# A change to a kernel

A Trainium2 kernel in raw Bass. Each change is traced through the code before it is run; then its result is given, and at the end why.

## The inputs

From the reference program:

~~~python
kernel_name = 'mk_xattn_ffn_d1_seqx_r4_9c4b88'
~~~

The reference program's inputs, by name, type and shape:

~~~text
x: float32 [2, 1024, 256]
ctx_1024: float32 [2, 77, 256]
L0_xattn_q_w: float32 [256, 256]
L0_xattn_q_b: float32 [256]
L0_xattn_kv_w: float32 [512, 256]
L0_xattn_kv_b: float32 [512]
L0_xattn_qn_w: float32 [16]
L0_xattn_qn_b: float32 [16]
L0_xattn_kn_w: float32 [16]
L0_xattn_kn_b: float32 [16]
L0_xattn_out_w: float32 [256, 256]
L0_xattn_out_b: float32 [256]
L0_ffn_gate_w: float32 [256, 8]
L0_ffn_w1: float32 [8, 256, 1024]
L0_ffn_b1: float32 [8, 1024]
L0_ffn_w2: float32 [8, 1024, 256]
L0_ffn_b2: float32 [8, 256]
~~~

## The kernel

This version passes the check below. Parts that the changes do not touch are left out, as marked.

~~~python
from contextlib import ExitStack
import concourse.bass as bass
from concourse import mybir
F32 = mybir.dt.float32
BF16 = mybir.dt.bfloat16
I32 = mybir.dt.int32
ALU = mybir.AluOpType
ACT = mybir.ActivationFunctionType
AX = mybir.AxisListType
P = 128
BATCH, SEQ, D = 2, 1024, 256
KEYS = 77
HEADS, HD = 16, 16
EXPERTS, FF = 8, 1024
KEY_TURNS = [(b, lo, hi) for b in range(BATCH) for lo, hi in ((0, 6), (6, 12), (12, HEADS))]
TOKENS = BATCH * SEQ
TILES = TOKENS // P
PAIRS = TILES // 2
PAIRS_B = PAIRS // BATCH
KD = D // P
KF = FF // P
BLOCKS = 2 * TOKENS // P + EXPERTS - 1
SLOTS = (EXPERTS - 1) * TOKENS + BLOCKS * P
ROWS = TOKENS + P
LN_EPS, HEAD_EPS = 1e-5, 1e-6
FRONT_STEPS = 22
ROTATE_STEPS = 6
NORM_STEPS = 4
OUTPUT_STEPS = 2
TAIL_STEPS = 4
ROUTE_STEPS = 18
BLOCK_STEPS = 2
KEY_PARTS = (1, 2, 3, 1, 2, 1)
PRODUCTS = len(KEY_PARTS)
STACK = PRODUCTS * HD
TURN_HEADS = 4
TURNS = HEADS // TURN_HEADS
W1_RING = 3
class Steps:
    def __init__(self, eng, sem, base=0):
        self.eng, self.sem, self.base, self.n = eng, sem, base, 0
    def __call__(self, ins):
        ins.then_inc(self.sem, 1)
        self.n += 1
    def sync(self):
        self.eng.wait_ge(self.sem, self.base + self.n)
def xattn_moe_kernel(nc, x, ctx_in, wqT, q_b, wkvT, kv_b, qn_w, qn_b, kn_w, kn_b, woT, out_b,
# ... lines 48 to 51 left out
    slot_table = nc.dram_tensor("slot_table", (SLOTS, 2), I32).ap()
    xn2_rows = nc.dram_tensor("xn2_rows", (ROWS, D), F32).ap()
    acc_rows = nc.dram_tensor("acc_rows", (ROWS, D), F32).ap()
    with ExitStack() as ctx:
        def sb(name, shape, dt=F32):
            return ctx.enter_context(nc.sbuf_tensor(name, shape, dt))
        def sem(name):
            return ctx.enter_context(nc.semaphore(name))
        banks = [ctx.enter_context(nc.psum_tensor(f"bank{n}", [P, 512], F32)) for n in range(8)]
        front_bank, tail_bank = banks[0], banks[1]
        cT_banks, kv_banks = banks[6:8], banks[2:4]
        key_banks = banks[4:8] + [banks[1], banks[2]]
# ... lines 64 to 66 left out
        max_ring = banks[3:6]
        route_bank = banks[2]
        hT_banks, y_bank, xg_bank = banks[6:8], banks[2], banks[0]
        ident, identb = sb("ident", [P, P]), sb("identb", [P, P], BF16)
# ... lines 71 to 77 left out
        blockid = sb("blockid", [1, BLOCKS])
        wq, wo = sb("wq", [P, KD, D]), sb("wo", [P, KD, D])
        bq, bo = sb("bq", [P, D]), sb("bo", [P, D])
        gw = sb("gw", [P, KD, EXPERTS])
        w1b = sb("w1b", [P, W1_RING, KD, FF])
        w2s = sb("w2s", [P, EXPERTS * KF, D])
# ... lines 84 to 101 left out
        bst, bst2 = sb("bst", [P, 2, 2, 8]), sb("bst2", [P, 2, 2, 8])
# ... lines 103 to 118 left out
        on = sb("on", [P, 2, D])
        oTs = sb("oTs", [P, 2, KD, P])
        xn2 = sb("xn2", [P, 2, D])
        xn2Ts = sb("xn2Ts", [P, 2, KD, P])
        lsub, pg = sb("lsub", [P, 2, EXPERTS]), sb("pg", [P, 2, EXPERTS])
        ahead_of = sb("ahead_of", [P, 2, EXPERTS, 2 * EXPERTS])[:]
# ... lines 125 to 147 left out
        names = """const_in rope_in wq_in wkv_in wo_in hw_in ctx_in x_first x_rest b1_in w2_in b2_in
# ... lines 149 to 152 left out
            s_done max_done m2_ready mT_done mTs_ready
            st_done exp_done pv_done o_ready oT_done oTs_ready a_done x1_ready xn2_ready xn2_stored
            acc_stored xn2T_done xn2Ts_ready logits_done lsub_ready gexp_done mask_ready rank_done
            slots_ready padded scattered entries_written cum_ready count_done meta_steps meta_ready
            table_in idx_ready gathered xgT_done xgTs_ready hT_done hbT_ready
# ... lines 158 to 160 left out
        def settled(eng):
            eng.sem_inc(s["paced"], 1)
        def steps(eng, step):
            step(-1, 0, front=True, ahead=True)
            step(0, 0, front=True, back=True, ahead=True)
            step(1, 0, front=True, back=True, tail=True, ahead=True)
            with eng.Fori(2, PAIRS_B) as i:
                step(i, 0, front=True, back=True, tail=True, route=True, ahead=True)
            with eng.Fori(PAIRS_B, PAIRS - 2) as i:
                step(i, 1, front=True, back=True, tail=True, route=True, ahead=True)
            step(PAIRS - 2, 1, front=True, back=True, tail=True, route=True)
            step(PAIRS - 1, 1, back=True, tail=True, route=True)
            step(PAIRS, 1, tail=True, route=True)
            step(PAIRS + 1, 1, route=True)
        w1_v = w1.rearrange("e (k p) f -> p (e k) f", p=P)
        block = ctx.enter_context(nc.Block())
        @block.sync
        def _(sp):
# ... lines 179 to 192 left out
            sp.dma_start(xall[:, 2:TILES, :], x_v[:, 2:TILES, :]).then_inc(s["x_rest"], 16)
            sp.dma_start(wo[:], woT.rearrange("(k p) n -> p k n", p=P)).then_inc(s["wo_in"], 16)
            sp.dma_start(bo[:], out_b.partition_broadcast(P)).then_inc(s["wo_in"], 16)
            sp.dma_start(gw[:], gate_w.rearrange("(k p) n -> p k n", p=P)).then_inc(s["wo_in"], 16)
            sp.dma_start(upper[:], c_upper).then_inc(s["wo_in"], 16)
            sp.dma_start(tokens[:], c_tokens).then_inc(s["wo_in"], 16)
# ... lines 199 to 209 left out
            sp.dma_start(b2s[:], b2.partition_broadcast(P)).then_inc(s["b2_in"], 16)
            def step(i, b, front=False, back=False, tail=False, route=False, ahead=False):
                t = i - 1
                if tail:
                    sp.wait_ge(s["x1_ready"], 2 * t + 2)
                    sp.dma_start(
                        acc_rows[0:TOKENS, :].rearrange("(t p) d -> p t d", p=P)[:, bass.ds(2 * t, 2), :],
                        xall[:, bass.ds(2 * t, 2), :]).then_inc(s["acc_stored"], 16)
                    sp.wait_ge(s["xn2_ready"], t + 1)
                    sp.dma_start(
                        xn2_rows[0:TOKENS, :].rearrange("(t p) d -> p t d", p=P)[:, bass.ds(2 * t, 2), :],
                        xn2[:]).then_inc(s["xn2_stored"], 16)
            steps(sp, step)
            def w1_load(n, place):
                e = sp.value_load(meta[0:1, 0, bass.ds(n, 1)], min_val=0, max_val=EXPERTS - 1)
                sp.dma_start(w1b[:, place, :, :], w1_v[:, bass.ds(KD * e, KD), :]).then_inc(w1_in[place], 16)
            def table_load(n):
                start = sp.value_load(meta[0:1, 1, bass.ds(n, 1)], min_val=0, max_val=SLOTS - P)
                sp.dma_start(table[:, bass.ds(n, 1), :],
                             slot_table[bass.ds(start, P), :].rearrange("p (a c) -> p a c", a=1)
                             ).then_inc(s["table_in"], 16)
                sp.wait_ge(s["table_in"], 16 * n + 16)
                settled(sp)
# ... lines 233 to 252 left out
        def _(pool):
            def normalised(which, n, buf, dst, ready):
# ... lines 255 to 258 left out
                if which == "x1":
                    pool.wait_ge(s["xn2_stored"], 16 * n + 16)
                    if not (isinstance(n, int) and n == 0):
                        pool.wait_ge(s["xn2T_done"], n)
                settled(pool)
                nc.gpsimd.tensor_tensor(dst[:], xall[:, bass.ds(2 * n, 2), :],
# ... lines 265 to 287 left out
            def bias_rows(n):
                pool.wait_ge(s["xn_ready"], n + 1)
                settled(pool)
                xs = xall[:, bass.ds(2 * n, 2), :]
                nc.gpsimd.tensor_tensor(xs, xs, bo[:].unsqueeze(1).to_broadcast([P, 2, D]), ALU.add
                                        ).then_inc(s["biased"], 1)
            def scatter(t):
                pool.wait_ge(s["slots_ready"], t + 1)
                settled(pool)
                for j in range(2):
                    for k in range(2):
                        nc.gpsimd.indirect_dma_start(
                            slot_table, bass.IndirectOffsetOnAxis(ap=slots[:, j, k:k + 1], axis=0),
                            entry[:, j, k, :], None).then_inc(s["scattered"], 16)
                pool.wait_ge(s["scattered"], 64 * t + 64)
                pool.sem_inc(s["entries_written"], 1)
            def step(i, front=False, route=False, written=False, ahead=False):
                if front:
                    rotate(i + 1)
                if route:
                    normalised("x1", i - 2, bst2, xn2, "xn2_ready")
                if written:
                    scatter(i - 3)
                if ahead:
                    normalised("x", i + 2, bst, xn, "xn_ready")
                    bias_rows(i + 2)
            nc.gpsimd.memset(power[:], -0.5).then_inc(s["power_ready"], 1)
            pool.wait_ge(s["power_ready"], 1)
            normalised("x", 0, bst, xn, "xn_ready")
            pool.wait_ge(s["padded"], 16)
            pool.sem_inc(s["entries_written"], 1)
            pool.wait_ge(s["x_rest"], 16)
            pool.wait_ge(s["wo_in"], 16 * 9)
            pool.wait_ge(s["tables_ready"], 1)
            bias_rows(0)
            step(-1, front=True, ahead=True)
            step(0, front=True, ahead=True)
            step(1, front=True, ahead=True)
            step(2, front=True, route=True, ahead=True)
            with pool.Fori(3, PAIRS - 2) as i:
                step(i, front=True, route=True, written=True, ahead=True)
            step(PAIRS - 2, front=True, route=True, written=True)
            step(PAIRS - 1, route=True, written=True)
            step(PAIRS, route=True, written=True)
            step(PAIRS + 1, route=True, written=True)
            step(PAIRS + 2, written=True)
            def gather(n):
                pool.wait_ge(s["table_in"], 16 * n + 16)
                settled(pool)
                nc.gpsimd.tensor_copy(gidx[:], table[:, bass.ds(n, 1), 0]).then_inc(s["idx_ready"], 1)
                pool.wait_ge(s["idx_ready"], n + 1)
                settled(pool)
                nc.gpsimd.indirect_dma_start(
                    xg, None, xn2_rows, bass.IndirectOffsetOnAxis(ap=gidx[:, 0:1], axis=0)
                ).then_inc(s["gathered"], 16)
            def add_back(n):
                settled(pool)
                nc.gpsimd.indirect_dma_start(
                    acc_rows, bass.IndirectOffsetOnAxis(ap=sidx[:, 0:1], axis=0), ys, None,
                    compute_op=ALU.add).then_inc(s["added"], 16)
            pool.wait_ge(s["xn2_stored"], 16 + 16 * PAIRS)
            pool.wait_ge(s["acc_stored"], 16 + 16 * PAIRS)
            gather(0)
            for n in range(1, 3):
                pool.wait_ge(s["xgT_done"], n)
                gather(n)
            with pool.Fori(0, BLOCKS - 3) as n:
                pool.wait_ge(s["xgT_done"], n + 3)
                gather(n + 3)
                pool.wait_ge(s["y_ready"], n + 1)
                add_back(n)
            for n in range(BLOCKS - 3, BLOCKS):
                pool.wait_ge(s["y_ready"], n + 1)
                add_back(n)
        @block.scalar
        def _(act):
            def bank_to(buf, bank):
                return nc.scalar.copy(buf[:].rearrange("p a b n -> p (a b n)"), bank[:])
            def rows_turned(f):
                act.wait_ge(s["xT_done"], f + 1)
                bank_to(xnTs, front_bank).then_inc(s["xnTs_ready"], 1)
            for b in range(BATCH):
                act.wait_ge(s["cT_done"], b + 1)
                nc.scalar.copy(cT[b], cT_banks[b][:, 0:KD * KEYS].rearrange("p (k n) -> p k n", k=KD)
                               ).then_inc(s["cTs_ready"], 1)
            for b in range(BATCH):
                act.wait_ge(s["kc_ready"], b + 1)
                nc.scalar.activation(ksq[b], kc[b], ACT.Square).then_inc(s["ksq_done"], 1)
            rows_turned(0)
            for n, (b, lo, hi) in enumerate(KEY_TURNS):
                act.wait_ge(s["kT_done"], n + 1)
                nc.scalar.copy(kT[b][:, lo:hi, :],
                               key_banks[n][0:STACK, :].bitcast(BF16)[:, 0:(hi - lo) * P]
                               .rearrange("p (h n) -> p h n", n=P)[:, :, 0:KEYS]).then_inc(s["kT_ready"], 1)
            def exp(i, g):
                act.wait_ge(s["st_done"], 8 * i + g + 1)
                nc.scalar.activation(probs[0:KEYS, 2 * g:2 * g + 2, :],
                                     score_banks[g % 2][0:KEYS, :].rearrange("p (a n) -> p a n", a=2),
                                     ACT.Exp).then_inc(s["exp_done"], 1)
            def step(i, b, front=False, back=False, tail=False, route=False, ahead=False):
                f, t, r = i + 1, i - 1, i - 2
                if front:
                    act.wait_ge(s["qc_ready"], f + 1)
                    nc.scalar.activation(qs[:], qc[:], ACT.Square).then_inc(s["qsq_done"], 1)
                if back:
                    exp(i, 0)
                    exp(i, 1)
                if tail:
                    act.wait_ge(s["oT_done"], t + 1)
                    bank_to(oTs, tail_bank).then_inc(s["oTs_ready"], 1)
                if back:
                    exp(i, 2)
                if route:
                    act.wait_ge(s["xn2T_done"], r + 1)
                    bank_to(xn2Ts, tail_bank if front else front_bank).then_inc(s["xn2Ts_ready"], 1)
                if back:
                    exp(i, 3)
                    exp(i, 4)
                if back:
                    exp(i, 5)
                    exp(i, 6)
                    exp(i, 7)
                if front:
                    act.wait_ge(s["qr_ready"], 2 * f + 2)
                    q4 = qr[:].rearrange("p a (h d) -> p (a h) d", d=HD)
                    for k in (1, 2):
                        nc.scalar.copy(qparts[:, :, :, k, :].rearrange("p a h d -> p (a h) d"), q4
                                       ).then_inc(s["qcopy_done"], 1)
                    act.wait_ge(s["q2_ready"], f + 1)
                    nc.scalar.copy(qparts[:, :, :, 4, :], qparts[:, :, :, 3, :]).then_inc(s["qcopy_done"], 1)
                    for n in range(TURNS):
                        act.wait_ge(s["qT_done"], TURNS * f + n + 1)
                        nc.scalar.copy(
                            qTs[:, TURN_HEADS * n:TURN_HEADS * (n + 1), :].rearrange("p h n -> p (h n)"),
                            turn_banks[n][0:STACK, :].bitcast(BF16)).then_inc(s["qTs_ready"], 1)
                if ahead:
                    rows_turned(i + 2)
                if route:
                    act.wait_ge(s["lsub_ready"], r + 1)
                    nc.scalar.activation(pg[:], lsub[:], ACT.Exp).then_inc(s["gexp_done"], 1)
                if front:
                    act.wait_ge(s["mT_done"], f + 1)
                    nc.scalar.copy(mTs[:], mT_bank[0:2 * HEADS, 0:P].bitcast(BF16)
                                   ).then_inc(s["mTs_ready"], 1)
            steps(act, step)
            def gelu(n):
                for a in range(2):
                    act.wait_ge(s["hbT_ready"], 2 * n + a + 1)
                    nc.scalar.activation(hTs[:, 4 * a:4 * a + 4, :], hbT[:, 4 * a:4 * a + 4, :],
                                         ACT.Gelu).then_inc(s["gelu_done"], 1)
            gelu(0)
            with act.Fori(1, BLOCKS) as n:
                act.wait_ge(s["y_done"], n)
                gelu(n)
        @block.tensor
        def _(pe):
            mm = nc.tensor.matmul
            pe.wait_ge(s["ctx_in"], 32)
            pe.wait_ge(s["const_in"], 32)
            for b in range(BATCH):
                for k in range(KD):
                    last = nc.tensor.transpose(cT_banks[b][:, k * KEYS:(k + 1) * KEYS],
                                               cin[b][:, k * P:(k + 1) * P], ident[0:KEYS, 0:KEYS])
                last.then_inc(s["cT_done"], 1)
            pe.wait_ge(s["prep"], 2)
            for b in range(BATCH):
                pe.wait_ge(s["cTs_ready"], b + 1)
                for k in range(KD):
                    last = mm(kv_banks[b][0:KEYS, :], cT[b][:, k, :], wkv[:, k, :], start=k == 0, stop=k == KD - 1)
                last.then_inc(s["kv_done"], 1)
            def scores(i, b, g):
                if g == 0:
                    pe.wait_ge(s["mTs_ready"], i + 1)
                if not (isinstance(i, int) and i == 0 and g < 2):
                    pe.wait_ge(s["exp_done"], 8 * i + g - 1)
                for a in range(2):
                    h = 2 * g + a
                    to = score_banks[g % 2][0:KEYS, a * 2 * P:(a + 1) * 2 * P]
                    mm(to, kT[b][:, h, :], qTs[:, h, :], start=True, stop=False)
                    last = mm(to, sel[:, h, :], mTs[:], start=False, stop=True)
                last.then_inc(s["st_done"], 1)
            def values(i, b, g):
                pe.wait_ge(s["exp_done"], 8 * i + g + 1)
                if g == 0 and not (isinstance(i, int) and i == 0):
                    pe.wait_ge(s["o_ready"], 2 * i)
                for j in range(2):
                    for h in (2 * g, 2 * g + 1):
                        last = mm(pv_banks[j][:, h * (HD + 1):(h + 1) * (HD + 1)],
                                  probs[0:KEYS, h, j * P:(j + 1) * P], vaug[b][:, h, :],
                                  start=True, stop=True)
                last.then_inc(s["pv_done"], 1)
            def query_turn(f, n, back):
                if n == 0:
                    pe.wait_ge(s["qparts_ready"], f + 1)
                if n == 3:
                    pe.wait_ge(s["qTs_ready"], TURNS * f + 1)
                if back and n in (1, 2):
                    pe.wait_ge(s["exp_done"], 8 * (f - 1) + 6 + n)
                for a in range(TURN_HEADS):
                    for j in range(2):
                        at = (2 * a + j) * P
                        last = nc.tensor.transpose(
                            turn_banks[n][0:STACK, :].bitcast(BF16)[:, at:at + P],
                            qparts[:, j, TURN_HEADS * n + a, :, :].rearrange("p t d -> p (t d)"), identb[:])
                last.then_inc(s["qT_done"], 1)
            def maxima(f, j):
                kb = k_of(f)
                for n in range(TURNS):
                    if j == 0:
                        pe.wait_ge(s["qTs_ready"], TURNS * f + n + 1)
                    if not (isinstance(f, int) and f == 0 and 4 * j + n < 3):
                        pe.wait_ge(s["max_done"], 8 * f + 4 * j + n - 2)
                    for a in range(TURN_HEADS):
                        h = TURN_HEADS * n + a
                        last = mm(max_ring[(4 * j + n) % 3][:, a * KEYS:(a + 1) * KEYS], qTs[:, h, j * P:(j + 1) * P],
                                  kb[:, h, :], start=True, stop=True)
                    last.then_inc(s["s_done"], 1)
            front_batch = [0]
            def k_of(f):
                return kT[front_batch[0]]
            def transposes(bank, src):
                for j in range(2):
                    for k in range(KD):
                        at = (KD * j + k) * P
                        last = nc.tensor.transpose(bank[:, at:at + P], src[:, j, k * P:(k + 1) * P], ident[:])
                return last
            def project(bank, lhs, w, n):
                for j in range(2):
                    for k in range(KD):
                        last = mm(bank[:, j * n:(j + 1) * n], lhs[:, j, k, :], w[:, k, :],
                                  start=k == 0, stop=k == KD - 1)
                return last
            def step(i, b, front=False, back=False, tail=False, route=False, ahead=False):
                f, t, r = i + 1, i - 1, i - 2
                if back:
                    scores(i, b, 0)
                    scores(i, b, 1)
                if tail:
                    pe.wait_ge(s["o_ready"], 2 * t + 2)
                    if not (isinstance(t, int) and t == 0):
                        pe.wait_ge(s["x1_ready"], 2 * t)
                    transposes(tail_bank, on).then_inc(s["oT_done"], 1)
                if back:
                    scores(i, b, 2)
                if tail:
                    pe.wait_ge(s["oTs_ready"], t + 1)
                if back:
                    values(i, b, 0)
                if route:
                    pe.wait_ge(s["xn2_ready"], r + 1)
                    transposes(tail_bank if front else front_bank, xn2).then_inc(s["xn2T_done"], 1)
                if tail and not front:
                    project(tail_bank, oTs, wo, D).then_inc(s["a_done"], 1)
                if back:
                    scores(i, b, 3)
                    scores(i, b, 4)
                if route:
                    pe.wait_ge(s["xn2Ts_ready"], r + 1)
                    if not (isinstance(r, int) and r == 0):
                        pe.wait_ge(s["slots_ready"], r)
                    project(route_bank, xn2Ts, gw, EXPERTS).then_inc(s["logits_done"], 1)
                if tail and front:
                    project(tail_bank, oTs, wo, D).then_inc(s["a_done"], 1)
                if back:
                    values(i, b, 1)
                    scores(i, b, 5)
                    scores(i, b, 6)
                    values(i, b, 2)
                    scores(i, b, 7)
                    values(i, b, 3)
                if back:
                    values(i, b, 4)
                if front:
                    query_turn(f, 0, back)
                    query_turn(f, 1, back)
                    query_turn(f, 2, back)
                if front:
                    query_turn(f, 3, back)
                if back:
                    values(i, b, 5)
                if front:
                    maxima(f, 0)
                if ahead:
                    pe.wait_ge(s["xn_ready"], f + 2)
                    transposes(front_bank, xn).then_inc(s["xT_done"], 1)
                if front:
                    maxima(f, 1)
                if route:
                    pe.wait_ge(s["mask_ready"], r + 1)
                    for j in range(2):
                        to = route_bank[:, (2 + j) * EXPERTS:(3 + j) * EXPERTS]
                        mm(to, upper[:, 0, :], mask[:, j, :], start=True, stop=False)
                        last = mm(to, upper[:, 1, :], cum[:, j, :], start=False, stop=True)
                    last.then_inc(s["rank_done"], 1)
                if ahead:
                    pe.wait_ge(s["xnTs_ready"], f + 2)
                    project(front_bank, xnTs, wq, D).then_inc(s["q_done"], 1)
                if front:
                    pe.wait_ge(s["m2_ready"], f + 1)
                    for j in range(2):
                        last = nc.tensor.transpose(
                            mT_bank[0:2 * HEADS, j * P // 2:(j + 1) * P // 2].bitcast(BF16),
                            m2[:, j, :, :].rearrange("p a h -> p (a h)"), identb[:])
                    last.then_inc(s["mT_done"], 1)
                if back:
                    values(i, b, 6)
                    values(i, b, 7)
            pe.wait_ge(s["xn_ready"], 1)
            transposes(front_bank, xn).then_inc(s["xT_done"], 1)
            pe.wait_ge(s["prep"], 3)
            pe.wait_ge(s["xnTs_ready"], 1)
            project(front_bank, xnTs, wq, D).then_inc(s["q_done"], 1)
            pe.wait_ge(s["kparts_ready"], 1)
            pe.wait_ge(s["vaug_ready"], BATCH)
            pe.wait_ge(s["wo_in"], 16 * 9)
            for n, (b, lo, hi) in enumerate(KEY_TURNS):
                for h in range(lo, hi):
                    last = nc.tensor.transpose(
                        key_banks[n][0:STACK, :].bitcast(BF16)[:, (h - lo) * P:(h - lo) * P + KEYS],
                        kparts[b][:, h, :, :].rearrange("p t d -> p (t d)"), identb[0:KEYS, 0:KEYS])
                last.then_inc(s["kT_done"], 1)
            pe.wait_ge(s["kT_ready"], len(KEY_TURNS))
            pe.wait_ge(s["wo_in"], 16 * 9)
            step(-1, 0, front=True, ahead=True)
            step(0, 0, front=True, back=True, ahead=True)
            step(1, 0, front=True, back=True, tail=True, ahead=True)
            step(2, 0, front=True, back=True, tail=True, route=True, ahead=True)
            front_batch[0] = 1
            step(3, 0, front=True, back=True, tail=True, route=True, ahead=True)
            with pe.Fori(PAIRS_B, PAIRS - 2) as i:
                step(i, 1, front=True, back=True, tail=True, route=True, ahead=True)
            step(PAIRS - 2, 1, front=True, back=True, tail=True, route=True)
            step(PAIRS - 1, 1, back=True, tail=True, route=True)
            step(PAIRS, 1, tail=True, route=True)
            step(PAIRS + 1, 1, route=True)
            pe.wait_ge(s["cum_ready"], 1)
            mm(tail_bank[:, 128:128 + EXPERTS], upper[:, 1, :], cum[:, 2, :], start=True, stop=True
               ).then_inc(s["count_done"], 1)
            def xg_turn(n):
                pe.wait_ge(s["gathered"], 16 * n + 16)
                for k in range(KD):
                    last = nc.tensor.transpose(xg_bank[:, k * P:(k + 1) * P], xg[:, k * P:(k + 1) * P], ident[:])
                last.then_inc(s["xgT_done"], 1)
            def expert_of(n):
                return pe.value_load(meta[0:1, 0, bass.ds(n, 1)], min_val=0, max_val=EXPERTS - 1)
            def up(n, m, place):
                pe.wait_ge(w1_in[place], 16 * m + 16)
                pe.wait_ge(s["xgTs_ready"], n + 1)
                for j in range(KF):
                    if j % 4 == 0 and not (isinstance(n, int) and n == 0):
                        pe.wait_ge(s["hbT_ready"], 2 * n + j // 4 - 1)
                    for k in range(KD):
                        last = mm(hT_banks[j // 4][:, (j % 4) * P:(j % 4 + 1) * P],
                                  w1b[:, place, k, j * P:(j + 1) * P], xgTs[:, k, :],
                                  start=k == 0, stop=k == KD - 1)
                    if j % 4 == 3:
                        last.then_inc(s["hT_done"], 1)
            def down(n, e):
                if not (isinstance(n, int) and n == 0):
                    pe.wait_ge(s["yb_ready"], n)
                for j in range(KF):
                    if j % 4 == 0:
                        pe.wait_ge(s["gelu_done"], 2 * n + j // 4 + 1)
                    last = mm(y_bank[:, 0:D], hTs[:, j, :],
                              w2s[:, bass.ds(KF * e + j, 1), :].rearrange("p a d -> p (a d)"),
                              start=j == 0, stop=j == KF - 1)
                last.then_inc(s["y_done"], 1)
# ... lines 655 to 660 left out
            def blocks(m):
                for j in range(W1_RING):
                    n = W1_RING * m + j
                    e = expert_of(n)
                    up(n + 1, m + (j + 1) // W1_RING, (j + 1) % W1_RING)
                    xg_turn(n + 2)
                    down(n, e)
# ... lines 668 to 678 left out
        def _(dve):
            v = nc.vector
            prep = Steps(dve, s["meta_steps"])
            def centre(w, sums):
                w3 = w.rearrange("p (h d) -> p h d", d=HD)
                prep(v.tensor_reduce(sums, w3, AX.X, ALU.add))
                prep.sync()
                return v.scalar_tensor_tensor(
                    out=w3, in0=sums.unsqueeze(2).to_broadcast(w3.shape), scalar=-1.0 / HD,
                    in1=w3, op0=ALU.mult, op1=ALU.add)
            def spreads(c, src, bst, which):
                for j in range(2):
                    c(v.bn_stats(bst[:, j, 0, 0:6], src(j)))
                c.sync()
                settled(dve)
                for j in range(2):
                    c(v.bn_aggr(bst[:, j, 1, 0:2], bst[:, j, 0, 0:6]))
                c.sync()
                v.tensor_scalar(bst[:, :, 1, 2:3], bst[:, :, 1, 1:2], LN_EPS, None, ALU.add
                                ).then_inc(s[which + "var_ready"], 1)
            def norm_front(c, f):
                spreads(c, lambda j: xall[:, bass.ds(2 * f + j, 1), :].rearrange("p a d -> p (a d)"), bst, "x")
            def biased_query(f):
                dve.wait_ge(s["q_done"], f + 1)
                v.tensor_tensor(qc[:], front_bank[:].rearrange("p (a n) -> p a n", a=2),
                                bq[:].unsqueeze(1).to_broadcast([P, 2, D]), ALU.add).then_inc(s["qc_ready"], 1)
            def query(f, c):
                dve.wait_ge(s["qsq_done"], f + 1)
                c(v.tensor_reduce(qrs[:], qs[:].rearrange("p a (h d) -> p (a h) d", d=HD), AX.X, ALU.add))
                c.sync()
                c(v.tensor_scalar(qrs[:], qrs[:], 1.0 / HD, HEAD_EPS, ALU.mult, ALU.add))
                c.sync()
                y, h = root[:, 0, :], root[:, 1, :]
                c(v.tensor_scalar(h.bitcast(I32), qrs[:].bitcast(I32), 1, None, ALU.arith_shift_right))
                c.sync()
                c(v.tensor_scalar(y.bitcast(I32), h.bitcast(I32), -1.0, float(0x5F3759DF), ALU.mult, ALU.add))
                c.sync()
                for n in range(3):
                    c(v.tensor_tensor(h, y, y, ALU.mult))
                    c.sync()
                    c(v.scalar_tensor_tensor(out=h, in0=h, scalar=-0.5, in1=qrs[:], op0=ALU.mult, op1=ALU.mult))
                    c.sync()
                    c(v.scalar_tensor_tensor(out=y, in0=h, scalar=1.5, in1=y, op0=ALU.add, op1=ALU.mult))
                    c.sync()
                dve.wait_ge(s["rotated"], f + 1)
                q3 = qr[:].rearrange("p a (h d) -> p (a h) d", d=HD)
                c(v.tensor_tensor(q3, q3, y.unsqueeze(2).to_broadcast(q3.shape), ALU.mult))
                c.sync()
                for j in range(2):
                    q3 = qr[:, j, :].rearrange("p (h d) -> p h d", d=HD)
                    v.tensor_tensor(q3, q3, ropeb[:, bass.ds(2 * f + j, 1), :].to_broadcast([P, HEADS, HD]),
                                    ALU.add).then_inc(s["qr_ready"], 1)
                dve.wait_ge(s["qr_ready"], 2 * f + 2)
                q4 = qr[:].rearrange("p a (h d) -> p a h d", d=HD)
                rest = qc[:].rearrange("p a (h d) -> p a h d", d=HD)
                c(v.tensor_copy(qparts[:, :, :, 0, :], q4))
                c.sync()
                c(v.tensor_tensor(rest, q4, qparts[:, :, :, 0, :], ALU.subtract))
                c.sync()
                v.tensor_copy(qparts[:, :, :, 3, :], rest).then_inc(s["q2_ready"], 1)
                dve.wait_ge(s["q2_ready"], f + 1)
                c(v.tensor_tensor(qparts[:, :, :, 5, :], rest, qparts[:, :, :, 3, :], ALU.subtract))
                c.sync()
                dve.wait_ge(s["qcopy_done"], 3 * f + 3)
                v.memset(gs[:, 3, :], 0.0).then_inc(s["qparts_ready"], 1)
            def maxima(f, j):
                for n in range(4):
                    dve.wait_ge(s["s_done"], 8 * f + 4 * j + n + 1)
                    v.tensor_reduce(mx[:, j, 4 * n:4 * n + 4],
                                    max_ring[(4 * j + n) % 3][:, 0:4 * KEYS].rearrange("p (h n) -> p h n", n=KEYS),
                                    AX.X, ALU.max).then_inc(s["max_done"], 1)
            def split_max(f, c):
                dve.wait_ge(s["max_done"], 8 * f + 8)
                c(v.tensor_copy(m2[:, :, 0, :], mx[:]))
                c.sync()
                v.tensor_tensor(m2[:, :, 1, :], mx[:], m2[:, :, 0, :], ALU.subtract).then_inc(s["m2_ready"], 1)
            def output(t, c):
                dve.wait_ge(s["pv_done"], 8 * t + 8)
                for j in range(2):
                    o3 = pv_banks[j][:, 0:HEADS * (HD + 1)].rearrange("p (h d) -> p h d", d=HD + 1)
                    c(v.reciprocal(rden[:, j, :].unsqueeze(2), o3[:, :, HD:HD + 1]))
                c.sync()
                for j in range(2):
                    o3 = pv_banks[j][:, 0:HEADS * (HD + 1)].rearrange("p (h d) -> p h d", d=HD + 1)
                    v.tensor_tensor(on[:, j, :].rearrange("p (h d) -> p h d", d=HD), o3[:, :, 0:HD],
                                    rden[:, j, :].unsqueeze(2).to_broadcast([P, HEADS, HD]), ALU.mult
                                    ).then_inc(s["o_ready"], 1)
            def residual(t, c):
                dve.wait_ge(s["a_done"], t + 1)
                dve.wait_ge(s["biased"], t + 1)
                for j in range(2):
                    xj = xall[:, bass.ds(2 * t + j, 1), :].rearrange("p a d -> p (a d)")
                    v.tensor_tensor(xj, xj, tail_bank[:, j * D:(j + 1) * D], ALU.add).then_inc(s["x1_ready"], 1)
                dve.wait_ge(s["x1_ready"], 2 * t + 2)
                settled(dve)
                spreads(c, lambda j: xall[:, bass.ds(2 * t + j, 1), :].rearrange("p a d -> p (a d)"), bst2, "x1")
            def logits_of():
                return route_bank[:, 0:2 * EXPERTS].rearrange("p (a e) -> p a e", a=2)
            def spread(ap):
                return ap.unsqueeze(2).to_broadcast([P, 2, EXPERTS])
            def choose(t, c):
                dve.wait_ge(s["logits_done"], t + 1)
                c(v.tensor_reduce(gs[:, 0, :], logits_of(), AX.X, ALU.max))
                c.sync()
                v.tensor_tensor(lsub[:], logits_of(), spread(gs[:, 0, :]), ALU.subtract
                                ).then_inc(s["lsub_ready"], 1)
                dve.wait_ge(s["lsub_ready"], t + 1)
                pairs = [P, 2, EXPERTS, EXPERTS]
                for k, op in enumerate((ALU.is_ge, ALU.is_gt)):
                    c(v.tensor_tensor(ahead_of[:, :, :, k * EXPERTS:(k + 1) * EXPERTS],
                                      lsub[:].unsqueeze(2).to_broadcast(pairs),
                                      lsub[:].unsqueeze(3).to_broadcast(pairs), op))
                c.sync()
                flat = ahead_of.rearrange("p a e n -> p a (e n)")
                order = expert[:, 2:2 + 2 * EXPERTS, :].rearrange("p a e -> p (a e)")
                c(v.tensor_tensor(flat, flat, order.unsqueeze(1).to_broadcast([P, 2, 2 * EXPERTS * EXPERTS]),
                                  ALU.mult))
                c.sync()
                c(v.tensor_reduce(rank[:], ahead_of, AX.X, ALU.add))
                c.sync()
                for k in range(2):
                    c(v.tensor_scalar(onehot[:, :, k, :], rank[:], float(k), None, ALU.is_equal))
                c(v.tensor_copy(cum[:, 0, :], cum[:, 2, :]))
                c.sync()
                c(v.tensor_tensor(mask[:], onehot[:, :, 0, :], onehot[:, :, 1, :], ALU.add))
                c.sync()
                c(v.tensor_tensor(cum[:, 1, :], cum[:, 0, :], mask[:, 0, :], ALU.add))
                c.sync()
                v.tensor_tensor(cum[:, 2, :], cum[:, 1, :], mask[:, 1, :], ALU.add
                                ).then_inc(s["mask_ready"], 1)
            def slot_entries(t, c):
                dve.wait_ge(s["gexp_done"], t + 1)
                c(v.tensor_tensor(posk[:], onehot[:], pg[:].unsqueeze(2).to_broadcast([P, 2, 2, EXPERTS]),
                                  ALU.mult))
                c.sync()
                c(v.tensor_reduce(top[:], posk[:], AX.X, ALU.add))
                c.sync()
                c(v.tensor_reduce(gs[:, 1, :], top[:], AX.X, ALU.add))
                c.sync()
                c(v.reciprocal(gs[:, 2, :], gs[:, 1, :]))
                c.sync()
                dve.wait_ge(s["rank_done"], t + 1)
                dve.wait_ge(s["entries_written"], t + 1)
                c(v.tensor_tensor(pos[:], route_bank[:, 2 * EXPERTS:4 * EXPERTS].rearrange("p (a e) -> p a e", a=2),
                                  expert[:, 1:2, :].to_broadcast([P, 2, EXPERTS]), ALU.add))
                c(v.tensor_tensor(entry[:].bitcast(F32)[:, :, :, 1], top[:],
                                  gs[:, 2, :].unsqueeze(2).to_broadcast([P, 2, 2]), ALU.mult))
                c(v.tensor_copy(entry[:, :, :, 0],
                                tokens[:, bass.ds(2 * t, 2)].unsqueeze(2).to_broadcast([P, 2, 2])))
                c.sync()
                c(v.tensor_tensor(posk[:], onehot[:], pos[:].unsqueeze(2).to_broadcast([P, 2, 2, EXPERTS]), ALU.mult))
                c.sync()
                with nc.allow_low_precision(reason="a sum of one whole number and zeros"):
                    v.tensor_reduce(slots[:], posk[:], AX.X, ALU.add).then_inc(s["slots_ready"], 1)
            def step(i, b, front=False, back=False, tail=False, route=False, ahead=False):
                f, t = i + 1, i - 1
                r = i - 2
                cf = Steps(dve, s["front_steps"], NORM_STEPS + FRONT_STEPS * f)
                co = Steps(dve, s["output_steps"], OUTPUT_STEPS * i)
                ct = Steps(dve, s["tail_steps"], TAIL_STEPS * t)
                cr = Steps(dve, s["route_steps"], ROUTE_STEPS * r)
                if tail and not back:
                    residual(t, ct)
                if front:
                    query(f, cf)
                if ahead:
                    norm_front(cf, f + 1)
                if route:
                    choose(r, cr)
                if front:
                    maxima(f, 0)
                    maxima(f, 1)
# ... lines 851 to 857 left out
                if back:
                    output(i, co)
                if tail and back:
                    residual(t, ct)
                if tail:
                    assert ct.n == TAIL_STEPS, ct.n
            v.memset(on[:, 0, :], 0.0).then_inc(s["prep"], 1)
# ... lines 865 to 957 left out
            m = Steps(dve, s["meta_steps"], prep_steps)
            m(v.tensor_scalar(nblki[:, 0, :], tail_bank[0:1, 128:128 + EXPERTS], float(P - 1), None, ALU.add))
            m.sync()
            m(v.tensor_scalar(nblki[:, 1, :], nblki[:, 0, :], P.bit_length() - 1, None, ALU.arith_shift_right))
# ... lines 962 to 984 left out
            def turned(n):
                dve.wait_ge(s["xgT_done"], n + 1)
                v.tensor_copy(xgTs.rearrange("p k n -> p (k n)"), xg_bank[:, 0:D]).then_inc(s["xgTs_ready"], 1)
            def expert_of(n):
                return dve.value_load(meta[0:1, 0, bass.ds(n, 1)], min_val=0, max_val=EXPERTS - 1)
            def bias(n, e):
                for a in range(2):
                    dve.wait_ge(s["hT_done"], 2 * n + a + 1)
                    if not (isinstance(n, int) and n == 0):
                        dve.wait_ge(s["gelu_done"], 2 * n + a - 1)
                    v.tensor_tensor(hbT[:, 4 * a:4 * a + 4, :], hT_banks[a][:].rearrange("p (j n) -> p j n", n=P),
                                    b1s[:, bass.ds(KF * e + 4 * a, 4)].unsqueeze(2).to_broadcast([P, 4, P]),
                                    ALU.add).then_inc(s["hbT_ready"], 1)
            def result(n, e):
                c = Steps(dve, s["block_steps"], BLOCK_STEPS * n)
                dve.wait_ge(s["y_done"], n + 1)
                v.tensor_tensor(yb, y_bank[:, 0:D], b2s[:, bass.ds(e, 1), :].rearrange("p a d -> p (a d)"),
                                ALU.add).then_inc(s["yb_ready"], 1)
                if not (isinstance(n, int) and n == 0):
                    dve.wait_ge(s["added"], 16 * n)
                c(v.tensor_copy(sidx[:], table[:, bass.ds(n, 1), 0]))
# ... lines 1006 to 1028 left out
def kernel(x, ctx_1024, L0_xattn_q_w, L0_xattn_q_b, L0_xattn_kv_w, L0_xattn_kv_b, L0_xattn_qn_w,
# ... lines 1030 to 1045 left out
    before = np.zeros((P, 2, P), bf16)
# ... lines 1047 to 1055 left out
    arrays = [x, ctx_1024, np.transpose(L0_xattn_q_w), L0_xattn_q_b, np.transpose(L0_xattn_kv_w),
# ... lines 1057 to 1060 left out
              np.tile(cos, (BATCH, 1)).astype(np.float32), np.tile(sin, (BATCH, 1)).astype(np.float32),
# ... lines 1062 to 1065 left out
    for n, a in enumerate(arrays):
        a = np.ascontiguousarray(a)
        given[f"in_{n}"] = a
        args.append(nc.dram_tensor(f"in_{n}", a.shape, mybir.dt.from_np(a.dtype), kind="ExternalInput").ap())
    args.append(nc.dram_tensor("out_0", (BATCH, SEQ, D), F32, kind="ExternalOutput").ap())
# ... lines 1071 to 1074 left out
~~~

## The check

Each version is built for the chip and then run in the instruction-level simulator with its race detector on. The run must end, and the outputs must be finite and agree with the reference within bounds. A version can fail by a data race, a semaphore race, a deadlock, NaN or inf, wrong values, a read of memory that it has not written, or a refusal by the build. The simulator fills memory that was never written with NaN and refuses most reads of bytes that still belong to an earlier tile. The race detector takes semaphore waits and drains, with what follows from them, as order. Queue order serves between TensorE's matmuls and transposes, except in the row-tile case below; on another engine it does not order a compute instruction's write after an earlier compute instruction's read, whatever the distance. It also counts as data races, when nothing orders them, two engines on one PSUM bank and 32-partition quadrant, reads included; two matmuls from different row tiles of one tiling mode into one bank and quadrant; and two Pool instructions in which different Q7 cores both read or both write the same 16 partitions, the cores being counted from each operand's start partition. A wait on an engine's compute instruction covers its earlier compute instructions. Most reads of SBUF or PSUM bytes last written under another tensor's name are refused, padding included.

## Change 1, to the kernel above

~~~diff
--- before.py
+++ after.py
@@ -390,23 +390,17 @@
                     act.wait_ge(s["qc_ready"], f + 1)
                     nc.scalar.activation(qs[:], qc[:], ACT.Square).then_inc(s["qsq_done"], 1)
                 if back:
-                    exp(i, 0)
-                    exp(i, 1)
+                    for g in range(3):
+                        exp(i, g)
                 if tail:
                     act.wait_ge(s["oT_done"], t + 1)
                     bank_to(oTs, tail_bank).then_inc(s["oTs_ready"], 1)
                 if back:
-                    exp(i, 2)
+                    for g in range(3, 8):
+                        exp(i, g)
                 if route:
                     act.wait_ge(s["xn2T_done"], r + 1)
-                    bank_to(xn2Ts, tail_bank if front else front_bank).then_inc(s["xn2Ts_ready"], 1)
-                if back:
-                    exp(i, 3)
-                    exp(i, 4)
-                if back:
-                    exp(i, 5)
-                    exp(i, 6)
-                    exp(i, 7)
+                    bank_to(xn2Ts, route_bank).then_inc(s["xn2Ts_ready"], 1)
                 if front:
                     act.wait_ge(s["qr_ready"], 2 * f + 2)
                     q4 = qr[:].rearrange("p a (h d) -> p (a h) d", d=HD)
@@ -522,50 +516,39 @@
                 if back:
                     scores(i, b, 0)
                     scores(i, b, 1)
+                    scores(i, b, 2)
+                    values(i, b, 0)
                 if tail:
                     pe.wait_ge(s["o_ready"], 2 * t + 2)
                     if not (isinstance(t, int) and t == 0):
                         pe.wait_ge(s["x1_ready"], 2 * t)
                     transposes(tail_bank, on).then_inc(s["oT_done"], 1)
                 if back:
-                    scores(i, b, 2)
+                    scores(i, b, 3)
+                    values(i, b, 1)
+                    scores(i, b, 4)
+                    values(i, b, 2)
                 if tail:
                     pe.wait_ge(s["oTs_ready"], t + 1)
+                    project(tail_bank, oTs, wo, D).then_inc(s["a_done"], 1)
                 if back:
-                    values(i, b, 0)
+                    for g in range(5, 8):
+                        scores(i, b, g)
+                        values(i, b, g - 2)
                 if route:
                     pe.wait_ge(s["xn2_ready"], r + 1)
-                    transposes(tail_bank if front else front_bank, xn2).then_inc(s["xn2T_done"], 1)
-                if tail and not front:
-                    project(tail_bank, oTs, wo, D).then_inc(s["a_done"], 1)
-                if back:
-                    scores(i, b, 3)
-                    scores(i, b, 4)
-                if route:
-                    pe.wait_ge(s["xn2Ts_ready"], r + 1)
                     if not (isinstance(r, int) and r == 0):
                         pe.wait_ge(s["slots_ready"], r)
-                    project(route_bank, xn2Ts, gw, EXPERTS).then_inc(s["logits_done"], 1)
-                if tail and front:
-                    project(tail_bank, oTs, wo, D).then_inc(s["a_done"], 1)
-                if back:
-                    values(i, b, 1)
-                    scores(i, b, 5)
-                    scores(i, b, 6)
-                    values(i, b, 2)
-                    scores(i, b, 7)
-                    values(i, b, 3)
-                if back:
-                    values(i, b, 4)
+                    transposes(route_bank, xn2).then_inc(s["xn2T_done"], 1)
                 if front:
                     query_turn(f, 0, back)
                     query_turn(f, 1, back)
                     query_turn(f, 2, back)
+                if route:
+                    pe.wait_ge(s["xn2Ts_ready"], r + 1)
+                    project(route_bank, xn2Ts, gw, EXPERTS).then_inc(s["logits_done"], 1)
                 if front:
                     query_turn(f, 3, back)
-                if back:
-                    values(i, b, 5)
-                if front:
                     maxima(f, 0)
                 if ahead:
                     pe.wait_ge(s["xn_ready"], f + 2)
~~~

### Trace

1. The diff, in order.
 - ACT `step`: exp 0..2, then the `oTs` copy, then exp 3..7, then the `xn2Ts` copy, which now reads `route_bank` (bank 2) instead of bank 1 or bank 0.
 - PE `step`, top: scores 0, 1, 2 and values 0 stand before the `on` transposes; then scores 3, values 1, scores 4, values 2.
 - PE tail: `project(tail_bank, oTs, wo, D)` with `a_done` follows `oTs_ready` at once, in every tail step.
 - PE: scores 5..7 alternate with values 3..5. The later `values(i, b, 5)` is gone; values 6 and 7 stay at the end.
 - PE route: `xn2_ready`, `slots_ready`, then transposes into `route_bank`. The logits move between query turns 2 and 3.
 - DVE, Pool and SP are unchanged.

2. Are all eight head pairs' turns still issued once and in order? Scores run 0,1,2,3,4,5,6,7. Values run 0,1,2, then g-2 = 3,4,5, then 6,7. `pv_done` reaches 8i+8 as `output` expects.

3. Can scores and exp lock? `scores(i,b,g)` waits for `exp_done` 8i+g-1, which is exp g-2. Scores 2 needs exp 0, and values 0 needs exp 0. ACT then does exp 1 and exp 2 and waits for `oT_done`. PE reaches the `on` transposes after values 0. These need `o_ready` 2t+2 = 2i, the same count values 0 needs, and DVE gives it in step i-1 from `pv_done` 8i. Scores 4 needs exp 2, which ACT issued before its `oT_done` wait. `oTs_ready` follows, then exp 3..7 against scores 3..7: values 5 needs exp 5, and scores 5 preceded it. No cycle.

4. Is `route_bank` free for 512 columns of transposes? The previous readers on DVE are `choose(r-1)` (logits, columns 0..15) and `slot_entries(r-1)` (ranks, columns 16..31). The `slots_ready` r wait now stands before `transposes(route_bank, xn2)`, and `slots_ready` comes after both reads. For r = 0 the bank was last used by key turn 5, whose ACT copy is covered by `kT_ready` 6.
 The ACT copy waits for `xn2T_done` r+1, the logits wait for `xn2Ts_ready` r+1, and DVE waits for `logits_done` r+1. The chain PE, ACT, PE, DVE is complete.
 The rank matmuls wait for `mask_ready`, later than the logits reads. Each group in the bank closes before the next begins, so `start` clears no open sum. The output is fp32 of 4 x 128 columns, one bank.

5. Is `tail_bank` still safe? The `on` transposes wait for `x1_ready` 2t (the residual reads of t-1). Projection waits for `oTs_ready` t+1. `xn2` no longer visits the bank. The names `score_banks`, `pv_banks`, `turn_banks` and `mT_bank` are bound in left-out lines; the waits on them are kept, so those banks are judged only through these waits.

6. Does the later logits position lock DVE? In a middle step i = 4: DVE runs query(5), norm_front(6), choose(2), maxima(5). `choose` needs `logits_done` 3. PE gives it after query turns 0..2, which need `qparts_ready` 6 from query(5), earlier on DVE, and ACT's `qcopy_done`. ACT gets there after the `xn2Ts` copy, whose transposes precede the query turns on PE. Turn 3 needs `qTs_ready` 21, available. `maxima(f,0)` on PE waits on `max_done` after the logits are issued. This flows.

7. Buffer reuse on ACT: `xn2Ts` (r) is overwritten after `xn2T_done` r+1, later on TensorE than project r-1; the Trainium skill says matmuls complete in program order. `oTs` likewise goes through `oT_done`. `probs` is rewritten after `st_done` of step i, later than values of step i-1.

8. What did the old place of `a_done` also carry? Formerly both projections stood behind `pe.wait_ge(s["xn2_ready"], r + 1)`, so DVE's `a_done` t+1 implied that Pool had finished `normalised("x1", r)`. Now `a_done` comes before that wait. Who relied on it? `residual(t)` ends in `spreads(..., bst2, "x1")`, which rewrites `bst2`, the buffer given to Pool's `normalised("x1", i - 2, bst2, xn2, ...)`.

9. Steps with `back` (i = 2..7): DVE runs `choose(r)` before `residual(t)`. `choose` waits for `logits_done` r+1, issued after PE's `xn2_ready` r+1. The protection survives there. In step 1 there is no route and no earlier reader.

10. Step PAIRS = 8 (tail and route, no back): `if tail and not back: residual(t, ct)` comes first on DVE, with t = 7, r = 6. Its waits are:
 - `a_done` 8. PE in step 8: `o_ready` 16, `x1_ready` 14, transposes, `oTs_ready` 8, project. No `xn2_ready` 7.
 - `biased` 8, from Pool's `bias_rows(7)` in Pool step 5.
 - `x1_ready` 16, its own.
 ACT in step 8 copies `oTs` first; the last `xn2` work behind it is r = 5.
 The last thing DVE could know of Pool is `entries_written` 6 in `slot_entries(5)`, that is `scatter(4)` in Pool step 7. `normalised("x1", 6)` is in Pool step 8, later.

11. Could another wait close it? `spreads` is printed whole: two `bn_stats` into `bst2[:, j, 0, 0:6]`, `c.sync()`, `settled(dve)`, two `bn_aggr` into `bst2[:, j, 1, 0:2]`, `c.sync()`, then the epsilon add into `[:, :, 1, 2:3]`. The syncs are on DVE's own counter, and `settled` only increments `paced`. Nothing waits for Pool.
 The statistics of pair 6 were signalled by the add at the end of residual(6), and Pool's read follows that signal. The next DVE work is residual(7). PE needs `x1_ready` 14 for it, which residual(6) sets before its spreads, so even that orders nothing after Pool's read. The body of `normalised` is partly left out. Its argument `buf` is `bst2`, and it has no other argument through which mean and variance could reach `xn2`.

12. The write of `bst2` for pair 7 and Pool's read for pair 6 are therefore unordered across two engines, where a semaphore is the only order. The detector reports missing order; if timing went badly, pair 6 would be normalised with pair 7's statistics, so wrong values are a secondary form.

13. Weighing: no deadlock or illegal operand was found, and the new use of bank 2 is closed by the moved `slots_ready` wait. The fault met first is the lost order on `bst2` in step 8, present on every schedule as missing order. The forecast is a data race between DVE's spreads in `residual(7)` and Pool's `normalised("x1", 6)`. What remains uncertain is only the left-out lines of `normalised`.

Verdict before the run: it fails with a data race (chance of passing: 10 in 100).

### Result

The version failed with a data race.

~~~text
RaceCondition: Single-core race (core 0)
WRITE(bst2) without proper synchronization with prior op READ(bst2) which is Pool instruction #134, but this WRITE is only synchronized with Pool instructions through #128.
Prior Instruction I-757 :  PL TensorTensor out=[dt.float32@xn2_set:[[512, 128], [1, 512]]] in=[dt.float32@xall_set+3072:[[4096, 128], [1, 512]], dt.float32@bst2_set+8:[[32, 128], [16, 2], [0, 256]]] op=AluOpType.subtract  update:S[x1_centred]++1
Current Instruction I-5034 : DVE BNStatsAggregate out=[dt.float32@bst2_set+8:[[32, 128], [1, 2]]] in=[dt.float32@bst2_set:[[32, 128], [1, 6]]]  update:S[tail_steps]++1
~~~

## Trying a fix

Steps 8 to 12 found it. Pool #134, I-757, is the `x1_centred` subtract of pair 6 reading `bst2_set+8`; DVE I-5034 is the `bn_aggr` of `residual(7)` rewriting it, synchronised only through Pool #128. DVE must wait for `xn2_ready` 7 in step PAIRS.

~~~diff
--- before.py
+++ after.py
@@ -822,4 +822,5 @@
                 cr = Steps(dve, s["route_steps"], ROUTE_STEPS * r)
                 if tail and not back:
+                    dve.wait_ge(s["xn2_ready"], r + 1)
                     residual(t, ct)
                 if front:
~~~

The wait puts Pool's whole `normalised("x1", 6)` before `residual(7)` rewrites `bst2`. Pool needs only the statistics of `residual(6)`, the stores and `xn2T_done` 6, so no cycle appears. The eighth `xn2_ready` increment needs the statistics of `residual(7)` and comes after the wait. `TAIL_STEPS` is unchanged. What remains is a second fault in the reordered PE and ACT steps, in banks bound on left-out lines. Chance of passing: 88 in 100.

The patched version passed the check.

The pass confirms that the order holds and no second fault shows; it was not run on a chip. The patch cures the fault, giving up overlap of `residual(7)`'s two `xall` adds and two `bn_stats` with Pool's `normalised("x1", 6)`; a wait before PE's projection in step PAIRS is another place (not run). "Pool needs only" is too narrow: `scatter(4)`, ahead in its queue, needs `slots_ready` 5. Where `xn2_ready` is incremented, and what its eighth increment needs, were guesses at left-out lines.

## Why change 1 failed

The rule is in the check: a write after another engine's read needs order from semaphore waits or drains, or from what follows from them. In the passing kernel PE waited for `xn2_ready` r + 1 = 7 before the projection that increments `a_done`, so DVE's wait for `a_done` 8 also covered Pool's read. The Trainium skill calls unsynchronised access by independent engines a real hazard. A chip could therefore normalise pair 6 with pair 7's statistics if Pool lags (not run).

The trace in hindsight. Steps 8 to 10 decided it and hold: `a_done` lost the `xn2_ready` wait, and step PAIRS has `residual(7)` before `choose(6)`. The message narrows the reported write to `bn_aggr` at offset 8; the `bn_stats` writes at offset 0 do not touch the mean Pool reads. Step 11 inferred Pool's use of `bst2` from an argument, since the body of `normalised` is partly left out; I-757 settles it. Step 10's place for `slot_entries(5)` also rested on left-out lines. Step 5 left four bank names unbound; the patched version's pass supports their waits.

To carry over. When an instruction is moved ahead of a wait, list every engine that waits on that instruction's semaphore, directly or through another engine, and check which buffer reuse the old wait covered for it, including in drain steps where the consumer's own order differs.
